# A change to a kernel

A Trainium2 kernel in raw Bass. Each change is traced through the code before it is run; then its result is given, and at the end why.

## The inputs

From the reference program:

~~~python
kernel_name = 'mk_conv_attn_hybrid_d2_conv_nchw256_r4_57004c'
~~~

The reference program's inputs, by name, type and shape:

~~~text
x: float32 [8, 64, 56, 56]
L0_conv_weight: float32 [64, 576]
L1_attn_Wq: float32 [64, 64]
L1_attn_bq: float32 [64]
L1_attn_Wk: float32 [64, 64]
L1_attn_bk: float32 [64]
L1_attn_Wv: float32 [64, 64]
L1_attn_bv: float32 [64]
L1_ffn_gate_w: float32 [64, 16]
L1_ffn_gate_b: float32 [16]
L1_ffn_w1: float32 [16, 64, 128]
L1_ffn_w2: float32 [16, 64, 128]
L1_ffn_w3: float32 [16, 128, 64]
~~~

## The kernel

This version passes the check below. Parts that the changes do not touch are left out, as marked.

~~~python
import concourse.bass as bass
from concourse import mybir
from contextlib import ExitStack
f32 = mybir.dt.float32
f32r = mybir.dt.float32r
i32 = mybir.dt.int32
u32 = mybir.dt.uint32
ALU = mybir.AluOpType
ACT = mybir.ActivationFunctionType
AX = mybir.AxisListType
BATCHES, CHANNELS, SIDE = 8, 64, 56
TOKENS = SIDE * SIDE
ROWS = 8
CHUNK = ROWS * SIDE
CHUNKS = TOKENS // CHUNK
ALL = BATCHES * CHUNKS
TILE = 112
PER = CHUNK // TILE
TILES = TOKENS // TILE
PAD = SIDE + 2
TAPS = 9
EXPERTS, HIDDEN, TOP = 16, 128, 2
SLOTS = 128
SORTED_MOST = TOP * TOKENS // SLOTS + EXPERTS - 1
# ... lines 25 to 45 stand in the diff
class Link:
    def __init__(self, engine, sem, start):
        self.engine, self.sem, self.start, self.count = engine, sem, start, 0
    def __call__(self, instruction, apart=False):
        instruction.then_inc(self.sem, 1)
        self.count += 1
        (wait_apart if apart else type(self.engine).wait_ge)(self.engine, self.sem, ONE + self.start + self.count)
class At:
    def __init__(self, u, c):
        self.u, self.c, self.static = u, c, isinstance(c, int)
        self.n = CHUNKS * u + c
        self.attends = 0 <= u < BATCHES
        self.ahead = self.attends and not (u == BATCHES - 1 and self.static and c == CHUNKS - 1)
        self.next_u = u + 1 if self.static and c == CHUNKS - 1 else u
        self.next_c = 0 if self.static and c == CHUNKS - 1 else c + 1
    def index(self, stage):
        first = CHUNKS * self.u - LAG[stage] + (self.c if self.static else 1)
        last = first if self.static else first + CHUNKS - 3
        if last < 0:
            return 0
        if first >= ALL:
            return ALL
        return CHUNKS * self.u - LAG[stage] + self.c
    def active(self, stage):
        if stage == "held":
            return self.attends
        if stage == "stats":
            return 0 <= self.u + 2 < BATCHES
        first = CHUNKS * self.u - LAG[stage] + (self.c if self.static else 1)
        return 0 <= first < ALL
    def batch(self, stage):
        return (CHUNKS * self.u - LAG[stage] + (self.c if self.static else 1)) // CHUNKS
    def chunk(self, stage):
        return self.index(stage) - CHUNKS * self.batch(stage)
# ... lines 80 to 88 left out
def build(nc, x, conv_w, wq, bq, wk, bk, wv, bv, gate_w, gate_b, w1, w2, w3, out):
    def scratch(name, shape):
        return nc.dram_tensor(name, shape, f32, kind="Internal").ap()
    sorted_x = [scratch(f"sorted_x{p}", (SORTED_TILES * SLOTS, CHANNELS)) for p in range(2)]
# ... lines 93 to 97 left out
    with ctx:
        def sb(name, shape, dt=f32):
            return ctx.enter_context(nc.sbuf_tensor(name, shape, dt))
        def pb(name, shape, dt=f32):
            return ctx.enter_context(nc.psum_tensor(name, shape, dt))
        ident = sb("ident", [128, 128])
        pair_mean = sb("pair_mean", [128, 128])
        before = sb("before", [TILE, TILE])
        ones = sb("ones", [TILE, TILE])
        minus_half = sb("minus_half", [128, PER])
# ... lines 108 to 130 left out
        xg_lo = sb("xg_lo", [128, ROWS + 2, PAD], f32r)
        x_conv = sb("x_conv", [CHANNELS, CHUNK])
# ... lines 133 to 139 stand in the diff
        xn_lo = sb("xn_lo", [128, CHUNK], f32r)
        qk_f = sb("qk_f", [128, 2, CHUNK])
# ... lines 142 to 154 left out
        t_now = sb("t_now", [TILE, PER, CHANNELS])
        xn2 = sb("xn2", [TILE, TILES, CHANNELS])
# ... lines 157 to 164 left out
        gates = sb("gates", [TILE, 4, 2, TILES])
# ... lines 166 to 181 left out
        fx = sb("fx", [SLOTS, SLICE, 2, CHANNELS])
# ... lines 183 to 186 left out
        hid = sb("hid", [SLOTS, 2, HIDDEN])
        hidT = sb("hidT", [HIDDEN, 2 * SLOTS])
# ... lines 189 to 195 left out
        ps_m = [pb(f"ps_m{i}", [128, 512]) for i in range(2)]
        ps_o = pb("ps_o", [128, 512])
        ps_x = pb("ps_x", [128, 512])
        ps_y = pb("ps_y", [128, 512])
        ps_z = pb("ps_z", [128, 512])
        started = ctx.enter_context(nc.semaphore("started"))
        names = """weights_in w12_in w_twice wt_done wt_ready w_link bq_ready consts pool_chain
            w12_link w12_ready x_st_in stats_done gn_link gn_mean_ready gn_mean_done gn_dev_ready gn_var_done
            gn_var_ready gn_rstd_ready gn_scale_ready xh_in xg_ready xg_hi_ready xg_lo_ready border_ready
            conv_done xconv_ready tt_done tok_ready ln_link ln_var ln_rstd xn_ready xt_done v_ready xn_hi_ready
# ... lines 206 to 214 stand in the diff
        block = ctx.enter_context(nc.Block())
        def cols(c):
            return bass.ds(c * CHUNK, CHUNK)
        def tiles(c):
            return bass.ds(c * PER, PER)
# ... lines 220 to 226 left out
        def _(sp):
            sp.wait_ge(started, 1)
            for half in range(2):
                rows = slice(64 * half, 64 * half + 64)
                sp.dma_start(raw_w[rows, 0:TAPS * CHANNELS], conv_w).then_inc(s["weights_in"], 16)
                for m, w in enumerate((wq, wk, wv)):
                    to = (TAPS + m) * CHANNELS
                    sp.dma_start(raw_w[rows, to:to + CHANNELS], w).then_inc(s["weights_in"], 16)
                sp.dma_start(bq_raw[rows, :], bq.rearrange("(c a) -> c a", a=1)).then_inc(s["weights_in"], 16)
                sp.dma_start(bk_s[rows, :], bk.rearrange("(c a) -> c a", a=1)).then_inc(s["weights_in"], 16)
            sp.dma_start(w_out[CHANNELS:VCOLS, 0:CHANNELS], bv.rearrange("(a c) -> a c", a=1)).then_inc(s["weights_in"], 16)
            sp.dma_start(gate_bb[:], gate_b.rearrange("(a c) -> a c", a=1).partition_broadcast(TILE)
                         .rearrange("p a c -> p (a c)")).then_inc(s["weights_in"], 16)
            sp.dma_start(gate_s[:], gate_w).then_inc(s["weights_in"], 16)
            sp.dma_start(w3s[:], w3.rearrange("e h c -> h e c")).then_inc(s["weights_in"], 16)
            def load_halo(b, c, first, rows, count):
                wait_apart(sp, s["xconv_ready"], ONE + count)
                for half in range(2):
# ... lines 245 to 250 stand in the diff
                    wait_apart(sp, s["stats_done"], ONE + n)
                    for half in range(2):
                        sp.dma_start(x_st[64 * half:64 * half + 64, :], x_v[at.u + 2, :, cols(at.c)])\
                            .then_inc(s["x_st_in"], 16)
                if at.active("combine"):
                    k = at.index("combine")
                    wait_apart(sp, s["c_ready"], ONE + k)
                    sp.dma_start(tc[:].rearrange("p a c -> p (a c)"),
                                 kept[bass.ds(k, 1)].rearrange("a p c -> (a p) c")).then_inc(s["tc_in"], 16)
                if at.u == -2 and at.static and at.c == CHUNKS - 1:
                    load_halo(0, 0, 0, slice(1, ROWS + 2), 0)
                if at.u == -1:
                    for pair in [at.c, at.c + 1] if at.static and at.c == CHUNKS - 1 else [at.c]:
                        wait_apart(sp, s["w12_ready"], ONE + pair)
                        for half in range(2):
                            for m, w in enumerate((w1, w2)):
                                sp.dma_start((th, up)[m][64 * half:64 * half + 64],
                                             w[bass.ds(pair * 2, 2)].rearrange("e c h -> c e h")).then_inc(s["w12_in"], 16)
                if at.active("post"):
                    r = at.index("post")
                    wait_apart(sp, s["o_used"], ONE + r + 1)
                    sp.dma_start(kept[bass.ds(r, 1)].rearrange("a p c -> (a p) c"),
                                 t_now[:].rearrange("p a c -> p (a c)")).then_inc(s["t_out_dma"], 16)
                if at.active("pre") and following is not None:
                    b, c, rows = following
                    load_halo(b, c, c * ROWS - 1 if rows.start == 0 else 0, rows, at.index("pre") + 1)
                if at.active("combine"):
# ... lines 278 to 283 stand in the diff
                    if at.batch("experts") >= 2:
# ... lines 285 to 300 stand in the diff
                    body(At(u, 0))
                    break
                body(At(u, 0), (u + 1, 1, everything))
                with sp.Fori(1, CHUNKS - 2) as c:
# ... lines 305 to 308 left out
            sp.wait_ge(s["stored"], ONE + 16 * ALL)
        @block.gpsimd
        def _(pool):
# ... lines 312 to 345 left out
            for p in range(2):
                for c in range(CHUNKS):
                    g.dma_start(sorted_x[p][c * SLICE * SLOTS:(c + 1) * SLICE * SLOTS]
                                .rearrange("(t p) c -> p t c", p=SLOTS), fy[:]).then_inc((s["scattered"], s["gathered"])[p], 16)
            pool.wait_ge(s["scattered"], ZEROS + 0)
            pool.wait_ge(s["gathered"], ZEROS + 0)
            def scatter(at):
                m, b = at.index("scatter"), at.batch("scatter")
# ... lines 354 to 360 stand in the diff
                for j in range(PER):
                    for k in range(TOP):
                        g.indirect_dma_start(
                            out=sorted_x[b % 2], out_offset=bass.IndirectOffsetOnAxis(ap=slot_to[:, k, j:j + 1], axis=0),
                            in_=row_now[:, j, :], in_offset=None).then_inc(s["scattered"], 16)
            def gather(at):
# ... lines 367 to 369 left out
                g.tensor_copy(slot_of[:], slot[:, b % 4, :, tiles(at.chunk("combine"))]).then_inc(s["slot_of_ready"], 1)
                wait_apart(pool, s["slot_of_ready"], ONE + k + 1)
                for j in range(PER):
                    for m, got in enumerate((got1, got2)):
                        g.indirect_dma_start(
                            out=got[:, j, :], out_offset=None, in_=sorted_y[b % 2],
                            in_offset=bass.IndirectOffsetOnAxis(ap=slot_of[:, m, j:j + 1], axis=0)).then_inc(s["gathered"], 16)
            def norm1(at):
                wait_apart(pool, s["ln_var"], ONE + at.index("pre") + 1)
# ... lines 379 to 390 stand in the diff
            iterations(pool, body)
        @block.scalar
        def _(act):
# ... lines 394 to 398 left out
            def normed(at):
                n, rows = at.index("pre"), halo(at)
                act.wait_ge(s["gn_scale_ready"], ONE + at.batch("pre") + 1)
# ... lines 402 to 405 left out
            def hold(at):
                wait_apart(act, s["o_used"], ONE + at.n)
                a.activation(tok_held[:], tok[:, tiles(at.c), :], ACT.Copy).then_inc(s["held"], 1)
            def tokens(at):
                n = at.index("pre")
                if at.attends:
                    act.wait_ge(s["held"], ONE + at.n + 1)
# ... lines 413 to 416 left out
            def turned(at):
# ... lines 418 to 420 left out
                a.activation(xn_hi[:], ps_y[:, 0:CHUNK], ACT.Copy).then_inc(s["xn_hi_ready"], 1)
                a.activation(v_s[at.batch("pre") % 2][:, tiles(at.c), 0:CHANNELS], xn[:, :, 0, :], ACT.Copy)\
                    .then_inc(s["v_ready"], 1)
            def query(at):
# ... lines 425 to 429 left out
            def key(at):
# ... lines 431 to 435 left out
            def turned2(at):
                r = at.index("post")
# ... lines 438 to 449 stand in the diff
                a.activation(out_s[:], ps_y[0:CHANNELS, 0:CHUNK], ACT.Copy).then_inc(s["out_ready"], 1)
            def expert(at, name, pair):
                f = at.index("experts") * PAIRS + pair
                if name == "fx":
                    act.wait_ge(s["fx_t_done"], ONE + f + 1)
                    act.wait_ge(s["h_done"], ONE + f)
                    a.activation(fx_hi[:], ps_z[:, 0:2 * SLOTS], ACT.Copy).then_inc(s["fx_hi_ready"], 1)
                elif name == "hidden":
                    act.wait_ge(s["h_done"], ONE + f + 1)
                    act.wait_ge(s["hid_ready"], ONE + f)
                    a.activation(th[:], ps_x[:].rearrange("p (t m h) -> p t m h", t=2, m=2)[:, :, 0, :],
                                 ACT.Tanh, scale=0.5).then_inc(s["th_ready"], 1)
# ... lines 462 to 477 stand in the diff
                a.activation(q_max[:], q_a[:, bass.ds(n % 2, 1), :].rearrange("p a c -> p (a c)").bitcast(f32), ACT.Copy)\
                    .then_inc(s["qmax_ready"], 1)
# ... lines 480 to 483 left out
            def body(at):
                if at.active("post"):
                    act.wait_ge(s["pv_done"], ONE + at.index("post") * TILES + TILES)
                    act.wait_ge(s["outp_done"], ONE + at.index("post"))
                    a.activation(z_s[:], ps_o[0:VCOLS, 0:CHUNK], ACT.Copy).then_inc(s["z_ready"], 1)
                for i in range(TILES):
                    if at.attends:
                        act.wait_ge(s["s_done"], ONE + at.n * TILES + (i + 1))
                        a.activation(prob[i % 4][:], ps_s[i % 2][0:TILE, 0:CHUNK], ACT.Exp).then_inc(s["p_ready"], 1)
# ... lines 493 to 499 stand in the diff
                        next_queries(at.n + 1)
                    if i == TILES - 1 and at.ahead:
                        next_shift(at.n + 1)
                if at.u == -1 and at.static and at.c == CHUNKS - 1:
# ... lines 504 to 507 left out
        def _(dve):
# ... lines 509 to 513 left out
            twice = xg_f[:].rearrange("p h w -> p (h w)")[:, 0:512]
            hi = k_a[0][:, 0:512]
            for g in range(3):
# ... lines 517 to 523 left out
                to = wT[:, 4 * g:4 * g + many, :].rearrange("p a b -> p (a b)")
                v.tensor_copy(to[0:64, :], ps_x[0:64, 0:128 * many])
                v.tensor_copy(hi[64:128, 0:128 * many], ps_x[64:128, 0:128 * many]).then_inc(s["w_link"], 1)
# ... lines 527 to 533 left out
            def expert_weights(pair, keys):
                dve.wait_ge(s["w12_in"], ONE + (pair + 1) * 4 * 16)
                dve.wait_ge(s["k_ready"], ONE + keys)
                for m, raw in enumerate((th, up)):
                    to = w12[:, bass.ds(pair * 2, 2), m * HIDDEN:(m + 1) * HIDDEN]
# ... lines 539 to 541 left out
                    dve.wait_ge(s["w12_link"], ONE + pair * 3 + 2 * m + 1)
                    last = v.tensor_tensor(to[64:128], raw[64:128], hi[64:128].bitcast(f32), ALU.subtract)
                    if m == 0:
                        last.then_inc(s["w12_link"], 1)
# ... lines 546 to 552 stand in the diff
                                     ALU.subtract))
                link(v.tensor_tensor(ln_q[:], ln_c[:], ln_c[:], ALU.mult))
# ... lines 555 to 561 stand in the diff
                v.bn_stats(gn_stats[:, bass.ds(at.c, 1), :].rearrange("p a b -> p (a b)"), x_st[:]).then_inc(s["stats_done"], 1)
                if not (at.static and at.c == CHUNKS - 1):
# ... lines 564 to 578 left out
            def normed(at):
                n, rows = at.index("pre"), halo(at)
# ... lines 581 to 583 left out
                v.tensor_copy(xg_hi[inner], xg_f[:, rows, :]).then_inc(s["xg_hi_ready"], 1)
# ... lines 585 to 592 left out
            def conv(at):
# ... lines 594 to 596 left out
                v.tensor_tensor(x_conv[:], ps_z[0:CHANNELS, 0:CHUNK],
                                xh[0:CHANNELS, 1:ROWS + 1, :].rearrange("p h w -> p (h w)"), ALU.add)\
                    .then_inc(s["xconv_ready"], 1)
# ... lines 600 to 606 stand in the diff
                                ln_s[:, 3, :].unsqueeze(2).unsqueeze(3).to_broadcast([TILE, PER, 2, CHANNELS]),
                                ALU.mult).then_inc(s["xn_ready"], 1)
            def turned(at):
                n = at.index("pre")
                dve.wait_ge(s["xn_hi_ready"], ONE + n + 1)
                v.tensor_tensor(xn_lo[:], ps_y[:, 0:CHUNK], xn_hi[:].bitcast(f32), ALU.subtract).then_inc(s["xn_lo_ready"], 1)
            def query(at):
                n, to = at.index("pre"), q_hl
# ... lines 615 to 620 left out
            def key(at):
# ... lines 622 to 630 left out
            def next_queries(n, c):
# ... lines 632 to 634 left out
                here = bass.ds(n % 2, 1)
# ... lines 636 to 638 left out
                v.tensor_copy(flat(q_a[64:128, here, :]), q_hl[0:64, cols(c)].bitcast(f32)).then_inc(s["qa_ready"], 1)
            def reduces(n, which):
                for m in which:
                    dve.wait_ge(s["max_done"], ONE + n * TILES + (m + 1))
                    v.tensor_reduce(max_part[:, m // CHUNKS, m % CHUNKS:m % CHUNKS + 1],
                                    ps_m[m % 2][0:TILE, 0:CHUNK], AX.X, ALU.max).then_inc(s["max_red"], 1)
            def max_total(n):
                dve.wait_ge(s["max_red"], ONE + (n + 1) * TILES)
                dve.wait_ge(s["shiftT_done"], ONE + n)
                v.tensor_reduce(max_neg[:], max_part[:], AX.X, ALU.max, negate=True).then_inc(s["maxneg_ready"], 1)
            def attended(at):
# ... lines 650 to 652 left out
                dve.wait_ge(s["held"], ONE + r + 1)
# ... lines 654 to 662 left out
            def rows(at):
                m = at.index("scatter")
                dve.wait_ge(s["scattered"], ZEROS + m * (16 * TOP * PER))
                v.tensor_copy(row_now[:], xn2[:, tiles(at.chunk("scatter")), :]).then_inc(s["row_ready"], 1)
# ... lines 667 to 681 stand in the diff
                wait_apart(dve, s["logit_used"], ONE + r + 1)
                for j in range(PER):
                    last = v.max(top8[:, j, :], logit[:, j, :])
                link(last, True)
                for j in range(PER):
                    last = v.max_index(top8_i[:, j, :], top8[:, j, :], logit[:, j, :])
                v.tensor_tensor(gate_d[:], top8[:, :, 1], top8[:, :, 0], ALU.subtract).then_inc(s["gate_d_ready"], 1)
                link(last)
                link(v.tensor_copy(top_f[:], top8_i[:, :, 0:TOP]))
                for m, pick in enumerate((pick1, pick2)):
                    last = v.tensor_tensor(pick[:, :, here].rearrange("p e t -> p t e"),
# ... lines 693 to 698 stand in the diff
                v.tensor_tensor(gates[:, b % 4, 1, here], gate_e[:], gates[:, b % 4, 0, here], ALU.mult)\
                    .then_inc(s["gate_ready"], 1)
            flat3 = lambda t: t[:].rearrange("p e t -> p (e t)")
# ... lines 702 to 707 stand in the diff
            def route_rank(b, link):
                link(v.tensor_tensor_scan(flat3(upto), not_first[:], flat3(in_tile), 0.0, ALU.mult, ALU.add))
                link(v.tensor_scalar(total_i[:], upto[:, :, TILES - 1], float(SLOTS - 1), None, ALU.add))
# ... lines 711 to 714 left out
            def route_runs(b, link):
# ... lines 716 to 720 left out
            def route_start(b, link):
                link(v.tensor_tensor(upto[:], upto[:], run_start[:].unsqueeze(2).to_broadcast([TILE, EXPERTS, TILES]), ALU.add))
            def route_slot(b, link, m):
                link(v.tensor_tensor(picks[:], (pick1, pick2)[m][:], upto[:], ALU.mult))
                link(v.tensor_reduce(slot_f[:, m, :], picks[:].rearrange("p e t -> p t e"), AX.X, ALU.add))
            def route_slots(b, link):
                v.tensor_copy(slot[:, b % 4, :, :], slot_f[:]).then_inc(s["slots_ready"], 1)
                dve.wait_ge(s["slots_ready"], ONE + b + 1)
            def route_experts(b, link, part):
                share = SORTED_TILES // 5
                these = slice(part * share, (part + 1) * share)
                ended = flat3(picks)[:, 0:share * EXPERTS].rearrange("p (j e) -> p j e", e=EXPERTS)
                link(v.tensor_tensor(ended, run_end[:].unsqueeze(1).to_broadcast([TILE, share, EXPERTS]),
                                     tile_f[:, these].unsqueeze(2).to_broadcast([TILE, share, EXPERTS]), ALU.is_le))
                link(v.tensor_reduce(tile_expert_f[:, these], ended, AX.X, ALU.add))
# ... lines 736 to 744 stand in the diff
                if name == "fx":
                    dve.wait_ge(s["fx_hi_ready"], ONE + f + 1)
                    v.tensor_tensor(fx_lo[:], ps_z[:, 0:2 * SLOTS], fx_hi[:].bitcast(f32), ALU.subtract)\
                        .then_inc(s["fx_lo_ready"], 1)
                elif name == "hidden":
                    dve.wait_ge(s["th_ready"], ONE + f + 1)
                    both = ps_x[:].rearrange("p (t m h) -> p t m h", t=2, m=2)
                    v.scalar_tensor_tensor(out=up[:], in0=th[:], scalar=1.0, in1=both[:, :, 0, :],
                                           op0=ALU.add, op1=ALU.mult).then_inc(s["f_link"], 1)
                    dve.wait_ge(s["f_link"], ONE + f + 1)
                    dve.wait_ge(s["ht_done"], ONE + f)
                    v.tensor_tensor(hid[:], up[:], both[:, :, 1, :], ALU.mult).then_inc(s["hid_ready"], 1)
            def combine(at):
                k, b = at.index("combine"), at.batch("combine")
                dve.wait_ge(s["gathered"], ZEROS + (k + 1) * (16 * TOP * PER))
                dve.wait_ge(s["tc_in"], ONE + (k + 1) * 16)
                link = Link(dve, s["c_link"], k * 2)
                for m, got in enumerate((got1, got2)):
                    last = v.tensor_tensor(got[:], got[:], gates[:, b % 4, m, tiles(at.chunk("combine"))].unsqueeze(2)
                                           .to_broadcast([TILE, PER, CHANNELS]), ALU.mult)
                link(last)
                link(v.tensor_tensor(got1[:], got1[:], got2[:], ALU.add))
# ... lines 767 to 773 stand in the diff
                b = at.batch("post")
                done = 0
                link = Link(dve, s["rt_link"], b * 22)
                for i in range(TILES):
                    if at.ahead:
                        reach = max_reach(i)
                        reduces(at.n + 1, range(done, reach))
                        done = reach
# ... lines 782 to 791 stand in the diff
                    if i == NEXT_QUERIES and at.ahead:
                        next_queries(at.n + 1, at.next_c)
# ... lines 794 to 805 left out
        def _(pe):
# ... lines 807 to 809 left out
            twice = xg_f[:].rearrange("p h w -> p (h w)")
# ... lines 811 to 818 left out
            def maxima(n, u, which):
                for m in which:
                    if m == 0:
                        pe.wait_ge(s["qmax_ready"], ONE + n + 1)
                    if m >= 2:
                        pe.wait_ge(s["max_red"], ONE + n * TILES + (m - 1))
# ... lines 825 to 853 left out
            class Bank:
                def __init__(self):
                    self.readers = []
                def take(self, *readers):
# ... lines 858 to 864 stand in the diff
                pe.wait_ge(s["xg_lo_ready"], ONE + n + 1)
                for k in range(TAPS):
                    for part in (xg_hi, xg_lo):
# ... lines 868 to 870 left out
            def tokens(at):
# ... lines 872 to 878 left out
            def turned(at):
# ... lines 880 to 890 left out
            def attended(at):
# ... lines 892 to 898 left out
            def turned2(at):
                r = at.index("post")
                bank_y.take(("r_t_ready", r + 1))
                wait_apart(pe, s["r_xn_ready"], ONE + r + 1)
                for j in range(PER):
                    last = t.transpose(ps_y[0:CHANNELS, j * TILE:(j + 1) * TILE], xn2_now[:, j, :], ident[0:TILE, 0:TILE])
                last.then_inc(s["r_t_done"], 1)
            def gate(at):
                r = at.index("post")
                bank_y.take(("logit_used", r + 1))
                for j in range(PER):
# ... lines 910 to 916 stand in the diff
                for j in range(PER):
                    last = t.transpose(ps_y[0:CHANNELS, j * TILE:(j + 1) * TILE], t_out[:, j, :], ident[0:TILE, 0:TILE])
                last.then_inc(s["c_t_done"], 1)
            def stats(at):
# ... lines 921 to 929 left out
            def route_total(b):
                bank_y.take(("total_ready", b + 1))
                pe.wait_ge(s["picks_ready"], ONE + b + 1)
                t.matmul(ps_y[0:TILE, 0:EXPERTS * TILES], ones[:], flat_picks, start=True, stop=True).then_inc(s["total_done"], 1)
            def route_rank(b):
                bank_y.take(("rank_ready", b + 1))
                t.matmul(ps_y[0:TILE, 0:EXPERTS * TILES], before[:], flat_picks, start=True, stop=True).then_inc(s["rank_done"], 1)
            picked = {}
# ... lines 938 to 945 stand in the diff
                        last = t.transpose(ps_z[:, j * SLOTS:(j + 1) * SLOTS],
                                           fx[:, 2 * pair + j, :, :].rearrange("p a b -> p (a b)"), ident[:])
                    last.then_inc(s["fx_t_done"], 1)
                    picked[pair] = [pe.value_load(
                        tile_expert[0:1, at.batch("experts") % 4,
                                    bass.ds(at.chunk("experts") * SLICE + 2 * pair + j, 1)],
                        min_val=0, max_val=EXPERTS - 1) for j in range(2)]
                elif name == "hidden":
                    bank_x.take(("hid_ready", f + 1))
                    pe.wait_ge(s["fx_lo_ready"], ONE + f + 1)
                    for j in range(2):
                        for part in (fx_hi, fx_lo):
                            last = t.matmul(ps_x[:, j * 2 * HIDDEN:(j + 1) * 2 * HIDDEN], part[:, j * SLOTS:(j + 1) * SLOTS],
                                            w12[:, bass.ds(picked[pair][j], 1), :].rearrange("p a b -> p (a b)"),
# ... lines 960 to 986 stand in the diff
                     ("gn_var_ready", min(max(at.u + 2, 0), BATCHES))]
                routes = at.static and at.c == 0 and at.active("post")
                done = 0
                for i in range(TILES):
# ... lines 991 to 994 left out
                    if at.ahead:
                        reach = max_reach(i)
                        maxima(at.n + 1, at.next_u, range(done, reach))
                        done = reach
# ... lines 999 to 1010 stand in the diff
                    shift(at.n + 1)
                if at.attends:
                    weigh(at, TILES - 1)
                if at.u == -1 and at.static and at.c == CHUNKS - 1:
                    maxima(0, 0, range(TILES))
                    bank_y.take()
                    shift(0)
# ... lines 1018 to 1024 stand in the diff
    import numpy as np
# ... lines 1026 to 1036 left out
~~~

## The check

Each version is built for the chip and then run in the instruction-level simulator with its race detector on. The run must end, and the outputs must be finite and agree with the reference within bounds. A version can fail by a data race, a semaphore race, a deadlock, NaN or inf, wrong values, a read of memory that it has not written, or a refusal by the build. The simulator fills memory that was never written with NaN and refuses most reads of bytes that still belong to an earlier tile.

## Change 1, to the kernel above

~~~diff
--- before.py
+++ after.py
@@ -25,21 +25,22 @@
 SLICE = -(-SORTED_MOST // CHUNKS)
 PAIRS = SLICE // 2
 SORTED_TILES = SLICE * CHUNKS
+FX_PARTS = ((0, 3), (3, PAIRS))
 VCOLS = CHANNELS + 1
 GN_EPS, LN_EPS = 1e-5, 1e-5
 ONE = 1
 ZEROS = 16 * CHUNKS
 assert SLICE % 2 == 0 and TOKENS % CHUNK == 0
 LAG = {"pre": -CHUNKS, "post": 1, "scatter": 1 + CHUNKS, "experts": 1 + 2 * CHUNKS, "combine": 1 + 3 * CHUNKS}
-STEPS = [(0, "scatter", "scatter"), (0, "pre", "normed"), (1, "post", "attended"), (2, "pre", "conv"),
-         (2, "held", "hold"), (3, "pre", "tokens"), (4, "pre", "norm1"), (5, "pre", "turned"), (6, "pre", "query"), (7, "pre", "key"),
-         (7, "combine", "gather"), (7, "scatter", "rows"), (8, "post", "norm2"), (9, "post", "turned2"), (10, "post", "gate"),
-         (15, "combine", "combine"), (18, "stats", "stats")]
-EXPERT_STEPS = [(1 + 5 * g, "fx", g) for g in range(PAIRS)] + [(2 + 5 * g, "hidden", g) for g in range(PAIRS)] + \
-               [(4 + 5 * g, "turn", g) for g in range(PAIRS)] + [(6 + 5 * g, "down", g) for g in range(PAIRS)]
-EXPERT_STEPS.sort(key=lambda x: (x[0], {"down": 0, "fx": 1, "hidden": 2, "turn": 3}[x[1]]))
-NEXT_QUERIES = 9
-MAX_FROM, MAX_TO = 11, 26
+STEPS = [(0, "pre", "normed"), (1, "post", "attended"), (2, "post", "norm2"), (2, "held", "hold"),
+         (3, "scatter", "rows"), (3, "pre", "conv"), (4, "post", "apply2"), (5, "pre", "tokens"),
+         (6, "post", "turned2"), (7, "pre", "norm1"), (8, "post", "gate"), (9, "post", "gate_exp"),
+         (9, "pre", "apply1"), (10, "post", "gates"), (10, "pre", "turned"), (12, "pre", "query"), (13, "pre", "key"),
+         (18, "combine", "combine"), (19, "combine", "combined"), (21, "stats", "stats")]
+EXPERT_STEPS = sorted((at + 5 * g, order, name, g) for g in range(PAIRS)
+                      for at, order, name in ((0, 1, "fx"), (2, 3, "hidden"), (5, 0, "turn"), (7, 2, "down")))
+NEXT_QUERIES = 11
+MAX_FROM, MAX_TO = 13, 27
 def wait_apart(engine, sem, value):
     engine.wait_ge(sem, value)
     engine.nop(nofuse=True)
@@ -133,7 +134,9 @@
         tok = sb("tok", [TILE, TILES, CHANNELS])
         tok_held = sb("tok_held", [TILE, PER, CHANNELS])
         ln_s = sb("ln_s", [TILE, 4, PER])
+        ln2_s = sb("ln2_s", [TILE, 4, PER])
         ln_c = sb("ln_c", [TILE, PER, CHANNELS])
+        ln2_c = sb("ln2_c", [TILE, PER, CHANNELS])
         ln_q = sb("ln_q", [TILE, PER, CHANNELS])
         xn = sb("xn", [TILE, PER, 2, CHANNELS])
         xn_hi = sb("xn_hi", [128, CHUNK], f32r)
@@ -206,9 +209,9 @@
             xn_lo_ready q_done k_done q_f_ready k_f_ready qk_link q_ready k_ready
             qa_ready qmax_ready max_done max_red maxneg_ready shiftT_done shift_ready s_done p_ready pv_done
             z_ready outp_done o_link o_used t_out_dma
-            ln2_link r_var r_rstd r_xn_ready r_t_done r_t_ready logit_done r_link logit_used gate_d_ready gate_e_ready
+            ln2_link r_var r_rstd r_xn_ready r_t_done r_t_ready logit_done r_link gates_link logit_used gate_d_ready gate_e_ready
             gate_ready picks_ready total_done total_ready rank_done rank_ready rt_link slots_ready experts_ready
-            slot_to_ready row_ready held scattered fx_in fx_t_done fx_hi_ready fx_lo_ready h_done th_ready f_link hid_ready ht_done
+            slot_to_ready row_ready held scattered fx_a_in fx_b_in fx_t_done fx_hi_ready fx_lo_ready h_done th_ready f_link hid_ready ht_done
             ht_ready y_done fy_ready fy_out slot_of_ready gathered tc_in c_link c_ready c_t_done out_ready
             stored""".split()
         s = {n: ctx.enter_context(nc.semaphore(n)) for n in names}
@@ -245,6 +248,21 @@
                     sp.dma_start(xh[64 * half:64 * half + 64, rows, :].rearrange("p h w -> p (h w)"),
                                  x_v[b, :, bass.ds(first * SIDE, (rows.stop - rows.start) * SIDE)])\
                         .then_inc(s["xh_in"], 16)
+            def load_slice(at, part):
+                nxt = At(at.next_u, at.next_c) if at.static else None
+                active, b, c, f = (at.active("experts"), at.batch("experts"), at.chunk("experts") + 1,
+                                   at.index("experts") + 1) if nxt is None else \
+                    (nxt.active("experts"), nxt.batch("experts"), nxt.chunk("experts"), nxt.index("experts"))
+                first, last = FX_PARTS[part]
+                if active:
+                    if part == 0:
+                        wait_apart(sp, s["scattered"], ZEROS + (b + 1) * (16 * TOP * TILES))
+                    if nxt is None or f > 0:
+                        wait_apart(sp, s["fx_t_done"], ONE + (f - 1) * PAIRS + last)
+                    for twice in range(2):
+                        sp.dma_start(fx[:, 2 * first:2 * last, twice, :],
+                                     sorted_x[b % 2][bass.ds((c * SLICE + 2 * first) * SLOTS, 2 * (last - first) * SLOTS)]
+                                     .rearrange("(t p) c -> p t c", p=SLOTS)).then_inc((s["fx_a_in"], s["fx_b_in"])[part], 16)
             def body(at, following=None):
                 if at.active("stats"):
                     n = at.n + 2 * CHUNKS
@@ -278,6 +296,7 @@
                     k = at.index("combine")
                     wait_apart(sp, s["out_ready"], ONE + k + 1)
                     sp.dma_start(out_v[at.batch("combine"), :, cols(at.chunk("combine"))], out_s[:]).then_inc(s["stored"], 16)
+                load_slice(at, 0)
                 if at.active("experts"):
                     f = at.index("experts")
                     wait_apart(sp, s["fy_ready"], ONE + (f + 1) * PAIRS)
@@ -285,16 +304,7 @@
                         wait_apart(sp, s["gathered"], ZEROS + (at.batch("experts") - 1) * (16 * TOP * TILES))
                     sp.dma_start(sorted_y[at.batch("experts") % 2][bass.ds(at.chunk("experts") * (SLICE * SLOTS), SLICE * SLOTS)]
                                  .rearrange("(t p) c -> p t c", p=SLOTS), fy[:]).then_inc(s["fy_out"], 16)
-                nxt = At(at.next_u, at.next_c) if at.static else None
-                active, b, c, f = (at.active("experts"), at.batch("experts"), at.chunk("experts") + 1,
-                                   at.index("experts") + 1) if nxt is None else \
-                    (nxt.active("experts"), nxt.batch("experts"), nxt.chunk("experts"), nxt.index("experts"))
-                if active:
-                    wait_apart(sp, s["scattered"], ZEROS + (b + 1) * (16 * TOP * TILES))
-                    wait_apart(sp, s["fx_t_done"], ONE + f * PAIRS)
-                    for twice in range(2):
-                        sp.dma_start(fx[:, :, twice, :], sorted_x[b % 2][bass.ds(c * (SLICE * SLOTS), SLICE * SLOTS)]
-                                     .rearrange("(t p) c -> p t c", p=SLOTS)).then_inc(s["fx_in"], 16)
+                load_slice(at, 1)
             everything = slice(0, ROWS + 2)
             for u in range(-2, BATCHES + 4):
                 if u == BATCHES + 3:
@@ -354,7 +364,8 @@
                 wait_apart(pool, s["slots_ready"], ONE + b + 1)
                 wait_apart(pool, s["scattered"], ZEROS + m * (16 * TOP * PER))
                 if b >= 2:
-                    wait_apart(pool, s["fx_in"], ONE + (b - 1) * CHUNKS * 32)
+                    wait_apart(pool, s["fx_a_in"], ONE + (b - 1) * CHUNKS * 32)
+                    wait_apart(pool, s["fx_b_in"], ONE + (b - 1) * CHUNKS * 32)
                 g.tensor_copy(slot_to[:], slot[:, b % 4, :, tiles(at.chunk("scatter"))]).then_inc(s["slot_to_ready"], 1)
                 wait_apart(pool, s["slot_to_ready"], ONE + m + 1)
                 wait_apart(pool, s["row_ready"], ONE + m + 1)
@@ -379,12 +390,11 @@
                 g.tensor_tensor(ln_s[:, 3, :], ln_s[:, 2, :], minus_half[0:TILE, :], ALU.pow).then_inc(s["ln_rstd"], 1)
             def norm2(at):
                 wait_apart(pool, s["r_var"], ONE + at.index("post") + 1)
-                g.tensor_tensor(ln_s[:, 3, :], ln_s[:, 2, :], minus_half[0:TILE, :], ALU.pow).then_inc(s["r_rstd"], 1)
-            events = {"scatter": scatter, "gather": gather, "norm1": norm1, "norm2": norm2}
+                g.tensor_tensor(ln2_s[:, 3, :], ln2_s[:, 2, :], minus_half[0:TILE, :], ALU.pow).then_inc(s["r_rstd"], 1)
             def body(at):
-                for _, stage, name in STEPS_POOL:
-                    if name in events and at.active(stage):
-                        events[name](at)
+                for stage, name in (("post", norm2), ("pre", norm1), ("combine", gather), ("scatter", scatter)):
+                    if at.active(stage):
+                        name(at)
                 if at.active("stats") and at.static and at.c == CHUNKS - 1:
                     wait_apart(pool, s["gn_var_ready"], ONE + at.u + 3)
                     g.tensor_tensor(gn_rstd[:], gn_var[:], minus_half[:, 0:1], ALU.pow).then_inc(s["gn_rstd_ready"], 1)
@@ -438,12 +448,12 @@
                 act.wait_ge(s["r_t_done"], ONE + r + 1)
                 act.wait_ge(s["logit_done"], ONE + r)
                 a.activation(xn2T[:], ps_y[0:CHANNELS, 0:CHUNK], ACT.Copy).then_inc(s["r_t_ready"], 1)
-            def gate(at):
+            def gate_exp(at):
                 r = at.index("post")
                 act.wait_ge(s["gate_d_ready"], ONE + r + 1)
                 act.wait_ge(s["gate_ready"], ONE + r)
                 a.activation(gate_e[:], gate_d[:], ACT.Exp).then_inc(s["gate_e_ready"], 1)
-            def combine(at):
+            def combined(at):
                 k = at.index("combine")
                 act.wait_ge(s["c_t_done"], ONE + k + 1)
                 act.wait_ge(s["stored"], ONE + k * 16)
@@ -462,16 +472,16 @@
                 elif name == "turn":
                     act.wait_ge(s["ht_done"], ONE + f + 1)
                     act.wait_ge(s["y_done"], ONE + f)
-                    a.activation(hidT[:], ps_z[:, 0:2 * SLOTS], ACT.Copy).then_inc(s["ht_ready"], 1)
+                    a.activation(hidT[:], (ps_z if at.attends else ps_m[0])[:, 0:2 * SLOTS], ACT.Copy).then_inc(s["ht_ready"], 1)
                 else:
                     act.wait_ge(s["y_done"], ONE + f + 1)
                     if pair == 0:
                         act.wait_ge(s["fy_out"], ONE + at.index("experts") * 16)
                     a.activation(fy[:, 2 * pair:2 * pair + 2, :],
-                                 ps_x[:, 0:2 * CHANNELS].rearrange("p (t c) -> p t c", c=CHANNELS),
+                                 (ps_x if at.attends else ps_m[1])[:, 0:2 * CHANNELS].rearrange("p (t c) -> p t c", c=CHANNELS),
                                  ACT.Copy, scale=0.5).then_inc(s["fy_ready"], 1)
             events = {"normed": normed, "hold": hold, "tokens": tokens, "turned": turned, "query": query, "key": key,
-                      "turned2": turned2, "gate": gate, "combine": combine}
+                      "turned2": turned2, "gate_exp": gate_exp, "combined": combined}
             def next_queries(n):
                 act.wait_ge(s["qa_ready"], ONE + n + 1)
                 wait_apart(act, s["max_done"], ONE + n * TILES)
@@ -493,7 +503,7 @@
                     for step, stage, name in STEPS:
                         if step == i and name in events and at.active(stage):
                             events[name](at)
-                    for step, name, pair in EXPERT_STEPS:
+                    for step, _, name, pair in EXPERT_STEPS:
                         if step == i and at.active("experts"):
                             expert(at, name, pair)
                     if i == NEXT_QUERIES and at.ahead:
@@ -546,7 +556,7 @@
                         dve.wait_ge(s["w12_link"], ONE + pair * 3 + 2)
                 last.then_inc(s["w12_ready"], 1)
                 dve.wait_ge(s["w12_ready"], ONE + pair + 1)
-            def layer_norm(link, source, var_sem, rstd_sem, n):
+            def layer_norm(link, source, var_sem, ln_c, ln_s):
                 link(v.tensor_reduce(ln_s[:, 0, :], source, AX.X, ALU.add))
                 link(v.tensor_scalar(ln_s[:, 1, :], ln_s[:, 0, :], 1.0 / CHANNELS, None, ALU.mult))
                 link(v.tensor_tensor(ln_c[:], source, ln_s[:, 1, :].unsqueeze(2).to_broadcast([TILE, PER, CHANNELS]),
@@ -555,7 +565,6 @@
                 link(v.tensor_reduce(ln_s[:, 1, :], ln_q[:], AX.X, ALU.add))
                 v.tensor_scalar(ln_s[:, 2, :], ln_s[:, 1, :], 1.0 / CHANNELS, LN_EPS, ALU.mult, ALU.add)\
                     .then_inc(s[var_sem], 1)
-                dve.wait_ge(s[rstd_sem], ONE + n + 1)
             def stats(at):
                 n = at.n + 2 * CHUNKS
                 dve.wait_ge(s["x_st_in"], ONE + (n + 1) * 32)
@@ -600,7 +609,10 @@
             def norm1(at):
                 n = at.index("pre")
                 dve.wait_ge(s["tok_ready"], ONE + n + 1)
-                layer_norm(Link(dve, s["ln_link"], n * 5), tok[:, tiles(at.c), :], "ln_var", "ln_rstd", n)
+                layer_norm(Link(dve, s["ln_link"], n * 5), tok[:, tiles(at.c), :], "ln_var", ln_c, ln_s)
+            def apply1(at):
+                n = at.index("pre")
+                dve.wait_ge(s["ln_rstd"], ONE + n + 1)
                 dve.wait_ge(s["xt_done"], ONE + n)
                 dve.wait_ge(s["v_ready"], ONE + n)
                 v.tensor_tensor(xn[:], ln_c[:].unsqueeze(2).to_broadcast([TILE, PER, 2, CHANNELS]),
@@ -667,15 +679,20 @@
             def norm2(at):
                 r = at.index("post")
                 dve.wait_ge(s["o_used"], ONE + r + 1)
-                layer_norm(Link(dve, s["ln2_link"], r * 5), t_now[:], "r_var", "r_rstd", r)
+                layer_norm(Link(dve, s["ln2_link"], r * 5), t_now[:], "r_var", ln2_c, ln2_s)
+            def apply2(at):
+                r = at.index("post")
+                if at.active("scatter"):
+                    dve.wait_ge(s["row_ready"], ONE + at.index("scatter") + 1)
+                dve.wait_ge(s["r_rstd"], ONE + r + 1)
                 for to in (xn2[:, tiles(at.chunk("post")), :], xn2_now[:]):
-                    last = v.tensor_tensor(to, ln_c[:], ln_s[:, 3, :].unsqueeze(2).to_broadcast([TILE, PER, CHANNELS]),
+                    last = v.tensor_tensor(to, ln2_c[:], ln2_s[:, 3, :].unsqueeze(2).to_broadcast([TILE, PER, CHANNELS]),
                                            ALU.mult)
                 last.then_inc(s["r_xn_ready"], 1)
             def gate(at):
                 r, b, here = at.index("post"), at.batch("post"), tiles(at.chunk("post"))
                 dve.wait_ge(s["logit_done"], ONE + r + 1)
-                link = Link(dve, s["r_link"], r * 6)
+                link = Link(dve, s["r_link"], r * 4)
                 v.tensor_tensor(logit[:], ps_y[0:TILE, 0:PER * EXPERTS].rearrange("p (t e) -> p t e", e=EXPERTS),
                                 gate_bb[:].unsqueeze(1).to_broadcast([TILE, PER, EXPERTS]), ALU.add)\
                     .then_inc(s["logit_used"], 1)
@@ -693,6 +710,9 @@
                                            expert_f[:].unsqueeze(1).to_broadcast([TILE, PER, EXPERTS]),
                                            top_f[:, :, m:m + 1].to_broadcast([TILE, PER, EXPERTS]), ALU.is_equal)
                 link(last)
+            def gates_of(at):
+                r, b, here = at.index("post"), at.batch("post"), tiles(at.chunk("post"))
+                link = Link(dve, s["gates_link"], r * 2)
                 dve.wait_ge(s["gate_e_ready"], ONE + r + 1)
                 link(v.tensor_scalar(gate_d[:], gate_e[:], 1.0, None, ALU.add))
                 link(v.reciprocal(gates[:, b % 4, 0, here], gate_d[:]))
@@ -702,6 +722,7 @@
             def route_pick(b):
                 dve.wait_ge(s["gate_ready"], ONE + (b + 1) * CHUNKS)
                 v.tensor_tensor(picks[:], pick1[:], pick2[:], ALU.add).then_inc(s["picks_ready"], 1)
+            def route_total(b, link):
                 dve.wait_ge(s["total_done"], ONE + b + 1)
                 v.tensor_copy(flat3(in_tile), ps_y[0:TILE, 0:EXPERTS * TILES]).then_inc(s["total_ready"], 1)
                 dve.wait_ge(s["total_ready"], ONE + b + 1)
@@ -736,9 +757,9 @@
                 if part == 4:
                     v.tensor_scalar(tile_expert[:, b % 4, :], tile_expert_f[:], float(EXPERTS - 1), None, ALU.min)\
                         .then_inc(s["experts_ready"], 1)
-            ROUTE = {12: route_rank, 13: route_runs, 14: route_start, 16: lambda b, l: route_slot(b, l, 0),
-                     17: lambda b, l: route_slot(b, l, 1), 18: route_slots,
-                     **{19 + k: (lambda b, l, k=k: route_experts(b, l, k)) for k in range(5)}}
+            ROUTE = {13: route_total, 14: route_rank, 15: route_runs, 16: route_start, 17: lambda b, l: route_slot(b, l, 0),
+                     18: lambda b, l: route_slot(b, l, 1), 19: route_slots,
+                     **{20 + k: (lambda b, l, k=k: route_experts(b, l, k)) for k in range(5)}}
             route_links = {}
             def expert(at, name, pair):
                 f = at.index("experts") * PAIRS + pair
@@ -767,7 +788,8 @@
                 dve.wait_ge(s["c_t_done"], ONE + k)
                 v.tensor_tensor(t_out[:], tc[:], got1[:], ALU.add).then_inc(s["c_ready"], 1)
             events = {"normed": normed, "conv": conv, "norm1": norm1, "turned": turned, "query": query, "key": key,
-                      "attended": attended, "rows": rows, "norm2": norm2, "gate": gate, "combine": combine,
+                      "apply1": apply1, "attended": attended, "rows": rows, "norm2": norm2, "apply2": apply2, "gate": gate,
+                      "gates": gates_of, "combine": combine,
                       "stats": stats}
             def body(at):
                 routes = at.static and at.c == 0 and at.active("post")
@@ -782,10 +804,10 @@
                     for step, stage, name in STEPS:
                         if step == i and name in events and at.active(stage):
                             events[name](at)
-                    for step, name, pair in EXPERT_STEPS:
+                    for step, _, name, pair in EXPERT_STEPS:
                         if step == i and at.active("experts"):
                             expert(at, name, pair)
-                    if routes and i == 11:
+                    if routes and i == 12:
                         route_pick(b)
                     if routes and i in ROUTE:
                         ROUTE[i](b, link)
@@ -858,7 +880,7 @@
                     for name, count in self.readers:
                         wait_apart(pe, s[name], ONE + count)
                     self.readers = list(readers)
-            bank_x, bank_y, bank_z = Bank(), Bank(), Bank()
+            bank_x, bank_y, bank_z, bank_turn, bank_down = Bank(), Bank(), Bank(), Bank(), Bank()
             def conv(at):
                 n = at.index("pre")
                 bank_z.take(("xconv_ready", n + 1))
@@ -910,7 +932,7 @@
                     last = t.matmul(ps_y[0:TILE, j * EXPERTS:(j + 1) * EXPERTS], xn2T[:, j * TILE:(j + 1) * TILE],
                                     gate_s[:], start=True, stop=True)
                 last.then_inc(s["logit_done"], 1)
-            def combine(at):
+            def combined(at):
                 k = at.index("combine")
                 bank_y.take(("out_ready", k + 1))
                 wait_apart(pe, s["c_ready"], ONE + k + 1)
@@ -938,8 +960,10 @@
             def expert(at, name, pair):
                 f = at.index("experts") * PAIRS + pair
                 if name == "fx":
+                    for (first, _), part in zip(FX_PARTS, ("fx_a_in", "fx_b_in")):
+                        if pair == first:
+                            pe.wait_ge(s[part], ONE + (at.index("experts") + 1) * 32)
                     if pair == 0:
-                        pe.wait_ge(s["fx_in"], ONE + (at.index("experts") + 1) * 32)
                         pe.wait_ge(s["experts_ready"], ONE + at.batch("experts") + 1)
                     bank_z.take(("fx_lo_ready", f + 1))
                     for j in range(2):
@@ -960,27 +984,30 @@
                                             start=(part is fx_hi), stop=(part is fx_lo))
                     last.then_inc(s["h_done"], 1)
                 elif name == "turn":
-                    bank_z.take(("ht_ready", f + 1))
+                    (bank_z if at.attends else bank_turn).take(("ht_ready", f + 1))
                     pe.wait_ge(s["hid_ready"], ONE + f + 1)
                     for j in range(2):
-                        last = t.transpose(ps_z[:, j * SLOTS:(j + 1) * SLOTS], hid[:, j, :], ident[:])
+                        last = t.transpose((ps_z if at.attends else ps_m[0])[:, j * SLOTS:(j + 1) * SLOTS], hid[:, j, :],
+                                           ident[:])
                     last.then_inc(s["ht_done"], 1)
                 else:
-                    bank_x.take(("fy_ready", f + 1))
+                    (bank_x if at.attends else bank_down).take(("fy_ready", f + 1))
                     pe.wait_ge(s["ht_ready"], ONE + f + 1)
                     for j in range(2):
-                        last = t.matmul(ps_x[:, j * CHANNELS:(j + 1) * CHANNELS], hidT[:, j * SLOTS:(j + 1) * SLOTS],
+                        last = t.matmul((ps_x if at.attends else ps_m[1])[:, j * CHANNELS:(j + 1) * CHANNELS], hidT[:, j * SLOTS:(j + 1) * SLOTS],
                                         w3s[:, bass.ds(picked[pair][j], 1), :].rearrange("p a b -> p (a b)"),
                                         start=True, stop=True)
                     last.then_inc(s["y_done"], 1)
             events = {"conv": conv, "tokens": tokens, "turned": turned,
                       "query": lambda at: project(at, 0, "q_f_ready", "q_done"),
                       "key": lambda at: project(at, 1, "k_f_ready", "k_done"),
-                      "attended": attended, "turned2": turned2, "gate": gate, "combine": combine, "stats": stats}
+                      "attended": attended, "turned2": turned2, "gate": gate, "combined": combined, "stats": stats}
             def body(at):
                 pre, post, f, k = (at.index(n) for n in ("pre", "post", "experts", "combine"))
                 bank_x.readers = [("fy_ready", f * PAIRS)]
                 bank_z.readers = [("ht_ready", f * PAIRS), ("xconv_ready", pre)]
+                bank_turn.readers = [("ht_ready", f * PAIRS), ("max_red", ALL * TILES)]
+                bank_down.readers = [("fy_ready", f * PAIRS), ("max_red", ALL * TILES)]
                 bank_y.readers = [] if at.attends and not (at.static and at.c == 0) else \
                     [("k_f_ready", pre), ("logit_used", post), ("out_ready", k),
                      ("rank_ready", min(max(at.u - (at.static and at.c == 0), 0), BATCHES)),
@@ -999,12 +1026,12 @@
                     for step, stage, name in STEPS:
                         if step == i and name in events and at.active(stage):
                             events[name](at)
-                    for step, name, pair in EXPERT_STEPS:
+                    for step, _, name, pair in EXPERT_STEPS:
                         if step == i and at.active("experts"):
                             expert(at, name, pair)
-                    if routes and i == 11:
+                    if routes and i == 13:
                         route_total(at.batch("post"))
-                    if routes and i == 12:
+                    if routes and i == 14:
                         route_rank(at.batch("post"))
                 if at.ahead:
                     bank_y.take()
@@ -1018,7 +1045,6 @@
             iterations(pe, body)
 def max_reach(i):
     return min(TILES, max(0, -(-(i - MAX_FROM + 1) * TILES // (MAX_TO - MAX_FROM))))
-STEPS_POOL = sorted(STEPS, key=lambda step: {"norm1": 0, "gather": 1, "norm2": 2, "scatter": 3}.get(step[2], 4))
 INPUTS = ["x", "L0_conv_weight", "L1_attn_Wq", "L1_attn_bq", "L1_attn_Wk", "L1_attn_bk", "L1_attn_Wv", "L1_attn_bv",
           "L1_ffn_gate_w", "L1_ffn_gate_b", "L1_ffn_w1", "L1_ffn_w2", "L1_ffn_w3"]
 def kernel(**inputs):
~~~

### Trace

1. Hunks in order.
- Constants: FX_PARTS, new STEPS and EXPERT_STEPS (four-field tuples), NEXT_QUERIES 9→11, MAX_FROM/MAX_TO 11/26→13/27.
- Buffers: `ln2_s`, `ln2_c`. Semaphores: `gates_link` added, `fx_in` split into `fx_a_in`/`fx_b_in`.
- SP: `load_slice` replaces the single fx load; part 0 is issued before the fy store, part 1 after it.
- Pool: scatter waits on both fx semaphores; norm2 uses `ln2_s`; the order becomes norm2, norm1, gather, scatter.
- ACT: `gate_exp` and `combined` are renames; turn and down read `ps_m` when the body does not attend.
- DVE: `layer_norm` is split from apply1/apply2; gate from gates_of; route_pick from route_total; ROUTE keys shift.
- PE: `bank_turn`/`bank_down` on `ps_m[0]`/`ps_m[1]`, fx waits split, route_total at 13, route_rank at 14.
- STEPS_POOL is removed.

2. Sizes. SORTED_MOST = 49+15 = 64, SLICE = 10, PAIRS = 5, so the parts cover pairs 0..2 and 3..4. Expert steps are fx 0,5,10,15,20; hidden 2..22; turn 5..25; down 7..27. The largest step is 27 and TILES is 28, so none is lost. Every loop over EXPERT_STEPS unpacks `step, _, name, pair`.

3. Are the split loads counted rightly? Each part issues two DMAs of 16, hence 32 per chunk, and PE waits `(index + 1) * 32` at pairs 0 and 3. First load: experts index 0 sits at u=2, c=1, so SP issues it in At(2,0) with f=0 and skips the fx_t_done wait; no earlier chunk exists. Next: in (2,1) nxt is None, f=1, and the waits are 0*5+3 and 0*5+5, which are the transposes of pairs 0..2 and 0..4 of chunk 0. At a static c=6 the next is At(u+1,0), index 7u-8, chunk 6 of batch u-2; the dynamic form gives chunk c for c=1..4, consistent. Destination `fx[:, 0:6, twice, :]` matches 768 rows, and 6:10 matches 512 rows. Offsets (c*10+6)*128 end at (c+1)*1280. Can load f+1 fill the count of load f? It is issued only after transposes that PE began after the full count, so two loads never share a semaphore in flight, the hazard the Trainium skill's DMA page describes. Part 1 has no `scattered` wait of its own, but SP issues it after part 0's wait in program order.

4. Does the DRAM buffer get overwritten early? Scatter of batch b writes `sorted_x[b % 2]` and waits both counts at (b-1)*7*32, all loads of batches 0..b-2. For b=2 that is 224 each, chunks 0..6 of batch 0. Closed by the two `wait_apart` lines.

5. Could the earlier `scattered` wait on SP make a cycle? In (u,0) it needs the scatter of batch u-2 chunk 6, done by Pool in that same body. That scatter needs `row_ready` (DVE step 3) and `slots_ready` of a batch routed at (u-1,0). Pool's gather ahead of it belongs to batch u-4, whose fy stores ended in (u-1,0). The fy store of (u,0) is first needed by ACT's down in (u,1) and by the gather of (u,1). No cycle. fx_t_done for pair 2 arrives at PE step 10 of the same body.

6. Pool order against DVE. DVE: norm2 at 2, apply2 at 4 waits `r_rstd`, norm1 at 7, apply1 at 9, combine at 18 waits `gathered`. Pool: norm2, norm1, gather, scatter. The order agrees; `rows` at step 3 waits only for the previous scatter. The stats tail of Pool follows scatter and is met by DVE at step 21.

7. The layer-norm buffers. norm2's results rest in `ln2_c`/`ln2_s`, so norm1 cannot overwrite them. `ln_q` is shared, but its reduce ends in a `link` wait before norm1 starts. `ln2_s[:, 3, :]` is rewritten by Pool only after the next r_var, which DVE raises after apply2. Five links stay per call, matching n*5 and r*5.

8. apply2 writes `xn2[:, tiles(chunk)]` for batch b while rows reads that chunk of batch b-1. rows is at step 3, apply2 at 4, and `dve.wait_ge(s["row_ready"], ... + 1)` closes it. `xn2_now`: PE's turned2 for r-1 finished before logit_done r, which the previous body's gate awaited.

9. Gate split. Links in gate: max, max_index, top_f, picks, four, matching r*4; gates_of: two, matching r*2. gate_d is rewritten only after `gate_e_ready`, so ACT's read is over. ACT waits `gate_ready` r before rewriting gate_e. Steps 8, 9, 10 run PE/DVE, ACT, DVE without a back reference.

10. Routing. gates at 10, route_pick at 12, PE route_total at 13 after key, DVE route_total at 13 after its key, rank at 14. PE waits `picks_ready` from step 12; its bank_y take waits for key's reader. route_total uses no link, so b*22 is unchanged. route_experts ends at 24.

11. Expert pipeline under the new spacing. Step 5 runs turn 0, then fx 1 on ps_z: the take waits `ht_ready`, and ACT runs turn before fx at the same step. Step 7 runs down 0, then hidden 1 on ps_x: ACT has the same order. turn g waits y_done of down g-1 at 5g+2, earlier than 5g+5. conv at step 3 takes ps_z after fx_lo_ready; turn 0 then waits xconv_ready. picked[0] survives fx 1 because the dictionary is per pair. Register allocation for four live values is not printed.

12. Non-attending bodies (u ≥ 8). PE writes and ACT reads use the same condition, and DVE reads neither turn nor down. ps_m's last maxima reader: n=55 is reduced in (7,5), so max_red reaches 56*28 = 1568 = ALL*TILES, the awaited value. At body starts ps_z's reader is listed as ht_ready and ps_x's as fy_ready, though those now read ps_m; ht_ready follows hid_ready, which follows h_done and fx_lo_ready, and fy_ready follows ht_ready, so both old readers are covered. `[128, 256]` and `[128, 128]` fp32 fit a 2 KiB bank, and each matmul has start=True.

13. Maxima window. reach is 2 at i=13 and 28 at i=26, two tiles per step. qmax_ready comes from step 11. next_queries now precedes query at 12: it reads cols(c+1) of batch u, or cols(0) of u+1 at c=6, while query writes cols(c). No overlap. For c=6, tile 6, the first to read the last key chunk, is reached at i=16, after key at 13. The interiors of query, key and next_queries are left out.

14. bank_y: tokens and turned2 now come before gate and turned; each goes through take. A body after an ahead body starts empty because of the closing `bank_y.take()`; at c=0 the listed readers cover key, gate, combined, rank and stats.

15. Space grows by about 1.1 KiB per partition, and no total can be formed. Two semaphores more.

16. Weighing: no fault stands. The riskiest new access is the turn/down use of ps_m, closed by `("max_red", ALL * TILES)`; next is apply2 over rows, closed by the row_ready wait. The forecast is a pass, with the remaining doubt in unseen lines.

Verdict before the run: it passes the check (chance of passing: 87 in 100).

### Result

The version passed the check.

## Why change 1 passed

A near version failed with a data race:

~~~text
RaceCondition: Single-core race (core 0)
WRITE(xn2) without proper synchronization with prior op READ(xn2) which is DVE instruction #929, but this WRITE is only synchronized with DVE instructions through #928.
Prior Instruction I-10382 : DVE TensorCopy out=[dt.float32@row_now_set:[[256, 112], [1, 256]]] in=[dt.float32@xn2_set:R[DVE_tmp_10389][[1792, 112], [1, 256]]]  update:S[row_ready]++1
Current Instruction I-10395 : DVE TensorTensor wait:S[r_rstd]>=R[DVE_tmp_10334] out=[dt.float32@xn2_set:R[DVE_tmp_10389][[1792, 112], [1, 256]]] in=[dt.float32@ln2_c_set:[[256, 112], [1, 256]], dt.float32@ln2_s_set+12:[[16, 112], [1, 4], [0, 64]]] op=AluOpType.mult 
~~~

From that version to this one:

~~~diff
--- before.py
+++ after.py
@@ -683,4 +683,6 @@
             def apply2(at):
                 r = at.index("post")
+                if at.active("scatter"):
+                    dve.wait_ge(s["row_ready"], ONE + at.index("scatter") + 1)
                 dve.wait_ge(s["r_rstd"], ONE + r + 1)
                 for to in (xn2[:, tiles(at.chunk("post")), :], xn2_now[:]):
~~~

The likeliest place to break was `xn2`. `rows` copies `xn2[:, tiles(at.chunk("scatter")), :]` into `row_now`, and `apply2` then overwrites those columns: the lags 1 + CHUNKS and 1 differ by one batch, so the chunk is the same. Both run on DVE.

In the kernel before the change, `rows` stood at step 7 and `norm2` at step 8. All five link waits of `layer_norm` came after the copy, so the write was ordered behind it. The change puts `norm2` at 2, `rows` at 3 and `apply2` at 4. The remaining wait, `r_rstd`, answers `r_var`, which DVE raised before the copy.

The near version lacks exactly the two `row_ready` lines. Its message names the pair: I-10382, the copy that increments `row_ready`, is DVE #929, while I-10395 waits only on `r_rstd` and is synchronized through #928 (likely the `r_var` instruction). Both name the same `xn2` offset register.

`dve.wait_ge(s["row_ready"], ONE + at.index("scatter") + 1)` waits for that copy itself. The deciding rule comes from the message: program order on DVE does not order this write after the read. What a chip would do without the wait is not run; the Trainium skill's measured case on VectorE is a read after a write, not this one.

The trace in hindsight. The forecast was right. Step 8 decided it: it set `rows` at step 3 against `apply2` at step 4, found the same chunk one batch apart, and closed it with the `row_ready` line, which together with its `if at.active("scatter"):` guard is all by which the near version differs. Step 16 ranked this second, after the use of `ps_m`. Step 13 left the interiors of query, key and `next_queries` open, and step 11 left open whether registers suffice for four live picks; the pass settles both for the build and the simulator.

To carry over. When one function is split and its halves are moved around another instruction on the same engine, recheck every overwrite of bytes which that instruction reads: a wait answering a signal raised before the read does not order the write, so look for a wait on the reader's own semaphore or, as with the link waits before the change, on that of a later compute instruction of that engine.
